# A change to a kernel

A Trainium2 kernel in raw Bass. Each change is traced through the code before it is run; then its result is given, and at the end why.

## The inputs

From the reference program:

~~~python
kernel_name = 'mk_xattn_seq_d4_seqx_r8_47b00c'
~~~

The reference program's inputs, by name, type and shape:

~~~text
x: float32 [16, 56, 256]
ctx_1024: float32 [16, 1500, 128]
pos_1xS: int32 [1, 56]
mask_BxS2_bk0: bool [16, 1500]
mask_BxS_ik0: int32 [16, 56]
L0_xattn_W_mem: float32 [256, 128]
L0_xattn_W_gate: float32 [256, 512]
L0_xattn_b_gate: float32 [256]
L0_xattn_norm_w: float32 [256]
L1_xattn_ln_q_g: float32 [256]
L1_xattn_ln_q_b: float32 [256]
L1_xattn_Wq: float32 [256, 1024]
L1_xattn_Wkv: float32 [128, 2048]
L1_xattn_Wo: float32 [1024, 256]
L1_xattn_attn_gate: float32 [1]
L1_xattn_ln_ff_g: float32 [256]
L1_xattn_ln_ff_b: float32 [256]
L1_xattn_W1: float32 [256, 1024]
L1_xattn_W2: float32 [1024, 256]
L1_xattn_ff_gate: float32 [1]
L2_xattn_ln_in_w: float32 [256]
L2_xattn_ln_post_attn_w: float32 [256]
L2_xattn_ln_post_cross_w: float32 [256]
L2_xattn_v_qkv: float32 [256, 768]
L2_xattn_l_qkv: float32 [256, 768]
L2_xattn_v_dense: float32 [256, 256]
L2_xattn_l_dense: float32 [256, 256]
L2_xattn_cq_w: float32 [256, 128]
L2_xattn_ckv_w: float32 [128, 256]
L2_xattn_cdense_w: float32 [128, 256]
L2_xattn_v_gate: float32 [256, 688]
L2_xattn_v_up: float32 [256, 688]
L2_xattn_v_down: float32 [688, 256]
L2_xattn_l_gate: float32 [256, 688]
L2_xattn_l_up: float32 [256, 688]
L2_xattn_l_down: float32 [688, 256]
L3_xattn_ln_q_g: float32 [256]
L3_xattn_ln_q_b: float32 [256]
L3_xattn_Wq: float32 [256, 1024]
L3_xattn_Wkv: float32 [128, 2048]
L3_xattn_Wo: float32 [1024, 256]
L3_xattn_attn_gate: float32 [1]
L3_xattn_ln_ff_g: float32 [256]
L3_xattn_ln_ff_b: float32 [256]
L3_xattn_W1: float32 [256, 1024]
L3_xattn_W2: float32 [1024, 256]
L3_xattn_ff_gate: float32 [1]
~~~

## The kernel

This version passes the check below. Parts that the changes do not touch are left out, as marked.

~~~python
import numpy as np
import concourse.bass as bass
from concourse import mybir
from concourse.alu_op_type import AluOpType as ALU
from contextlib import ExitStack
F32 = mybir.dt.float32
F32R = mybir.dt.float32r
BF16 = mybir.dt.bfloat16
U8 = mybir.dt.uint8
I32 = mybir.dt.int32
ACT = mybir.ActivationFunctionType
AX = mybir.AxisListType
B, S, D, C, KEYS = 16, 56, 256, 128, 1500
PAD = 64
TOKENS = B * S
NT = TOKENS // 128
TILES = (range(0, 4), range(4, NT))
# ... lines 18 to 36 left out
L0U = B // 2
# ... lines 38 to 52 left out
    def wait_ge(self, sem, value):
        if value > self.most.get(sem.name, 0):
            self.most[sem.name] = value
            self.e.wait_ge(sem, value)
# ... lines 57 to 59 left out
        self.who, self.made, self.emptied = [], [], []
# ... lines 61 to 77 left out
def build(nc, io, out):
    with ExitStack() as ctx:
        def sem(name):
            return ctx.enter_context(nc.semaphore(name))
        def sbuf(name, width, dt=F32, scope=ctx):
            return scope.enter_context(nc.sbuf_tensor(name, [128, width], dt))[:, :]
        psum = [ctx.enter_context(nc.psum_tensor(f"bank{i}", [128, 512], F32)) for i in range(8)]
# ... lines 85 to 94 left out
        ident = sbuf("ident", 128)
# ... lines 96 to 122 left out
        def parts(name, width):
# ... lines 124 to 246 left out
        prod = Products(s_made, {"act": s_emptied_act, "dve": s_emptied_dve})
# ... lines 248 to 254 left out
        s_sc, s_mx, s_nx = sem("s_scores"), sem("s_max"), sem("s_negmax")
# ... lines 256 to 262 left out
        s_flags, s_rope, s_rot, s_rot_sum = sem("s_flags"), sem("s_rope"), sem("s_rotated"), sem("s_rotated_sum")
# ... lines 264 to 277 left out
        s_n_own, s_n_sum, s_n_out, s_n_zero = sem("s_n_own"), sem("s_n_sum"), sem("s_n_out"), sem("s_n_zero")
        s_n_rrc = sem("s_n_recip_rows_out")
# ... lines 280 to 292 left out
        class Norm:
            def __init__(self, kind, g, bias, masked, place, squares):
# ... lines 295 to 298 left out
                self.rows, self.parts = [[], []], [{}, {}]
            def plan(self, h):
                for _ in TILES[h]:
# ... lines 302 to 305 left out
                self.mask.append([row_steps.step() for _ in range(2)] if self.masked else [])
                self.rows[0] += [row_steps.step() for _ in TILES[h]]
                if self.masked:
                    self.rows[1] += [row_act_steps.step() for _ in TILES[h]]
            def turn(self, h, at=None):
                for m in range(2 if self.masked else 1):
                    for k in range(2):
                        self.parts[h][m, k] = prod.take("act" if self.bias else "dve", at)
# ... lines 314 to 324 left out
        q0_prod = [prod.take(either()) for _ in range(2)]
        mc_prod = [prod.take("dve") for _ in range(NT)]
        mcT_prod = {(k, h): prod.take("act") for k in range(2) for h in range(2)}
        gate_prod = [prod.take("dve") for _ in range(NT)]
        sq_steps, l0_var, l0_root, l0_rstd, x_ready = [], [], [], [], []
        class Gated:
            def __init__(self, l):
                self.l = l
                self.q_norm = Norm("layer", f"L{l}_ln_q_g", f"L{l}_ln_q_b", False, [rows_of(XN[:, 0])], None)
                for h in range(2):
                    if l == 1:
                        sq_steps.extend(stat_steps.step() for _ in TILES[h])
# ... lines 337 to 339 left out
                        x_ready.extend(row_steps.step() for _ in TILES[h])
                    self.q_norm.plan(h)
                self.q_norm.turn(0)
            def plan(self):
                self.q_norm.plan_cut(0), self.q_norm.plan_cut(1)
                self.wq_cut = [high_low(w_cut_steps) for _ in range(2)]
                self.q, self.absorbed, self.order = {}, {}, []
                for half in range(2):
                    for j in range(9):
                        if (half, j) == (0, 5):
                            self.q_norm.turn(1)
# ... lines 351 to 360 left out
                self.wo_cut = [high_low(w_cut_steps) for _ in wo_parts]
                self.w1_cut = [high_low(w_cut_steps) for _ in range(2)]
# ... lines 363 to 365 left out
                self.wo = [prod.take("dve") for _ in range(NT - 1)]
# ... lines 367 to 378 left out
                self.down = [prod.take("dve") for _ in range(NT - 1)]
# ... lines 380 to 384 left out
        g1 = Gated(1)
        g1.plan()
        in_norm = g1.next_norm
# ... lines 388 to 393 left out
        cd_prod = [prod.take("dve", t) for t in TILES[0]]
# ... lines 395 to 398 left out
        cd_prod += [prod.take("dve") for _ in TILES[1][:-1]]
        gu_prod, gu_order = {}, []
        for half in range(2):
            for m in range(2):
                for n in range(len(IT)):
                    if (half, m, n) == (0, 0, 2):
                        cd_prod.append(prod.take("dve", 7))
# ... lines 406 to 409 left out
                    gu_order.append(("gu", m, n, half))
                    at = 0 if (half, m, n) == (0, 0, 0) else None
                    gu_prod["gate", m, n, half] = prod.take("act", at)
                    gu_prod["up", m, n, half] = prod.take("dve")
        dn_prod = [prod.take("dve") for _ in range(NT - 1)]
        g3 = Gated(3)
        dn_prod.append(prod.take("dve"))
        g3.plan()
        J = {"q0": 1, "l0": 2, "l1": 3, "l2q": 4, "l3": 5, "l3ff": 6}
        def bank(i):
            return psum[prod.banks[i]]
# ... lines 421 to 426 stand in the diff
                for j, t in enumerate(TILES[h]):
                    on.wait_ge(*n.rows[m][t])
                    x = e.transpose(bank(i)[:, 128 * j:128 * j + 128], n.place[m][t][:, 128 * k:128 * k + 128], ident)
                x.then_inc(s_made, 1)
        def tiles_of(h):
            return slice(TILES[h][0], TILES[h][-1] + 1)
        def dve_rows(e, on, n, h):
            ts = tiles_of(h)
            on.wait_ge(*n.stat[TILES[h][-1]])
            src, eps, scale = ((mean_var[:, ts, 1], 1e-5, 1.0) if n.kind == "layer"
                               else (st[:, 3, ts], 1e-6, 1.0 / D))
            e.tensor_scalar(st[:, 0, ts], src, scale, eps, ALU.mult, ALU.add).then_inc(s_row, 1)
            on.wait_ge(*n.root[h])
            e.reciprocal(st[:, 2, ts], st[:, 1, ts]).then_inc(s_row, 1)
            on.wait_ge(*n.rstd[h])
            if n.masked:
                on.wait_ge(s_flags, 3)
                for m in range(2):
                    e.tensor_tensor(st[:, 4 + m, ts], st[:, 2, ts], expert[:, m, ts], ALU.mult).then_inc(s_row, 1)
# ... lines 446 to 454 left out
        def turned(n, h):
            width = 128 * len(TILES[h])
            for (m, k), i in n.parts[h].items():
                at = 2 + k if n.kind == "layer" else 2 * m + k
                yield i, XT[:, at, 512 * h:512 * h + width], width, k
        def dve_norm_out(e, on, n, h):
            for i, dst, width, k in turned(n, h):
                on.wait_ge(*prod.made[i])
                e.tensor_scalar(dst, bank(i)[:, 0:width], vec(n.g, k), None, ALU.mult).then_inc(s_emptied_dve, 1)
        def act_root(e, on, var, h):
            ts = tiles_of(h)
            on.wait_ge(*var[h])
            e.activation(st[:, 1, ts], st[:, 0, ts], ACT.Sqrt).then_inc(s_root, 1)
# ... lines 468 to 472 left out
        def act_norm_out(e, on, n, h):
            for i, dst, width, k in turned(n, h):
                on.wait_ge(*prod.made[i])
                e.activation(dst, bank(i)[:, 0:width], ACT.Identity, scale=vec(n.g, k),
# ... lines 477 to 481 left out
        def dve_norm_cut(e, on, n, h):
            for i, whole, width, k in turned(n, h):
                on.wait_ge(*prod.emptied[i])
                cols = slice(512 * h, 512 * h + width)
                cut(e, on, n.cut[h][k], XT_r[:, k, cols], XT_r[:, 2 + k, cols], whole)
        def norm_out(on, n, h):
            for i in n.parts[h].values():
                on.wait_ge(*prod.emptied[i])
# ... lines 490 to 504 left out
        def dve_residual(e, on, products, gate, n, tiles):
            for t in tiles:
                i = products[t]
                on.wait_ge(*prod.made[i])
                if gate is None:
                    x = e.tensor_tensor(X[:, t, :], bank(i)[:, 0:D], X[:, t, :], ALU.add)
                else:
                    x = e.scalar_tensor_tensor(X[:, t, :], bank(i)[:, 0:D], gates[:, gate:gate + 1], X[:, t, :],
                                               ALU.mult, ALU.add)
                x.then_inc(s_emptied_dve, 1)
                if n:
                    on.wait_ge(*prod.emptied[i])
# ... lines 517 to 525 left out
        def pe_q0(e, on):
            on.wait_ge(s_w["l0"], 48)
            for half, i in enumerate(q0_prod):
                for k in range(2):
                    x = e.matmul(bank(i)[:, 0:HALF * S], w_mem[:, k, :],
# ... lines 531 to 533 left out
        def out_q0(e, on, me):
            on.wait_ge(s_q0_zeroed, 1)
            for half, i in enumerate(q0_prod):
                empty(e, on, i, me, q0T[:, HALF * half:HALF * half + HALF, 0:S], real(bank(i)[:, 0:HALF * S]),
# ... lines 538 to 552 left out
                    on.wait_ge(s_pv, u - 1)
                for lo, hi in ((0, 112), (112, KP)):
                    e.dma_start(kn0[b % 4][lo:hi, :], ctx_rows[b, lo:hi, :]).then_inc(s_l0_kn[b % 4], 16)
        def pe_l0(e, on):
            for s in range(L0U + 2):
                if s < L0U:
                    for c in range(CH):
                        for n in range(2):
                            b = 2 * s + n
                            on.wait_ge(s_l0_kt[b % 4], 16 * (b // 4 + 1))
                            on.wait_ge(s_mx, 3 * (s - 1) + c + 1)
# ... lines 564 to 569 stand in the diff
                    on.wait_ge(s_l0_ed, u + 1)
                    on.wait_ge(s_ov, u - 1)
                    for n in range(2):
                        b = 2 * u + n
                        on.wait_ge(s_l0_kn[b % 4], 32 * (b // 4 + 1))
                        for k in range(KT):
                            x = e.matmul(psum[6 + u % 2][:, PAD * n:PAD * n + PAD],
                                         kn0[b % 4][0:KP, k * C:(k + 1) * C],
                                         l0_p_T[u % 2][0:KP, k, PAD * n:PAD * n + PAD],
                                         start=(k == 0), stop=(k == KT - 1))
                    x.then_inc(s_pv, 1)
                if 1 <= s <= L0U:
                    u = s - 1
                    on.wait_ge(s_l0_norm, 2 * u + 2)
                    for c in range(CH):
# ... lines 585 to 588 left out
                        for k in range(4):
                            x = e.transpose(psum[3 + c][0:KP, 128 * k:128 * k + 128],
                                            l0_scores[u % 2][:, (4 * c + k) * KP:(4 * c + k + 1) * KP], ident)
                        x.then_inc(s_tr, 1)
            join(e, on, J["l0"])
        def l0_evacuate(e, on, u, c, done):
# ... lines 595 to 597 left out
            src = psum[3 + c][0:KP, :].rearrange("p (k r) -> p k r", k=4)
            x = e.copy(dst, src) if c < 2 else e.tensor_copy(dst, src)
            x.then_inc(done, 1)
        def act_l0(e, on):
            act_l0_keys(e, on, 0)
            act_l0_keys(e, on, 1)
            for s in range(L0U + 1):
                if s < L0U:
# ... lines 606 to 608 left out
                if 2 <= s < L0U:
# ... lines 610 to 614 left out
        def dve_l0(e, on):
            for s in range(L0U + 2):
                if s < L0U:
                    for c in range(CH):
# ... lines 619 to 621 left out
                        e.tensor_tensor_reduce(
                            out=l0_scores[s % 2][:, c * CHK:(c + 1) * CHK], in0=psum[c][:, 0:CHK],
                            in1=l0_zeros[:, c * CHK:(c + 1) * CHK], scale=1.0, scalar=-BIG,
                            op0=ALU.add, op1=ALU.max, accum_out=mx[:, s % 2, c:c + 1]).then_inc(s_mx, 1)
                    on.wait_ge(s_mx, 3 * s + 3)
                    e.tensor_reduce(mx[:, s % 2, 3:4], mx[:, s % 2, 0:3], AX.X, ALU.max,
                                    negate=True).then_inc(s_nx, 1)
                if s >= 2:
                    u = s - 2
                    on.wait_ge(s_pv, u + 1)
                    e.tensor_copy(mcT[:, PAIR * u:PAIR * u + PAIR].rearrange("p (b q) -> p b q", b=2),
                                  psum[6 + u % 2][:, 0:128].rearrange("p (b q) -> p b q", b=2)[:, :, 0:S]
                                  ).then_inc(s_ov, 1)
                if s < L0U:
# ... lines 636 to 640 left out
                if 1 <= s <= L0U:
# ... lines 642 to 645 left out
        def sp_l0_gate(e, on):
# ... lines 647 to 649 left out
            e.dma_start(b_gate, io["b_gate"].to_broadcast([128, D])).then_inc(w, 16)
            e.dma_start(norm_w, io["norm_w"].to_broadcast([128, D])).then_inc(w, 16)
            e.dma_start(X, io["x"]).then_inc(w, 16)
            e.dma_start(vecs, io["vectors"]).then_inc(s_const, 16)
            e.dma_start(gates, io["gates"].to_broadcast([128, 4])).then_inc(s_const, 16)
        def pe_l0_gate(e, on):
            on.wait_ge(s_w["l0b"], 80)
            for t, i in enumerate(mc_prod):
                bank_free(on, i)
                e.matmul(bank(i)[:, 0:D], mcT[:, 128 * t:128 * t + 128], w_memT, start=True,
                         stop=True).then_inc(s_made, 1)
            for (k, h), i in mcT_prod.items():
                bank_free(on, i)
                e.matmul(bank(i)[:, 0:HALF * S], w_memT[:, 128 * k:128 * k + 128],
                         mcT[:, HALF * S * h:HALF * S * (h + 1)], start=True, stop=True).then_inc(s_made, 1)
            for t, i in enumerate(gate_prod):
                bank_free(on, i)
                on.wait_ge(*prod.emptied[mcT_prod[1, 1]])
                for k in range(4):
                    x = e.matmul(bank(i)[:, 0:D], XT[:, k, 128 * t:128 * t + 128], w_gateT[:, k, :],
                                 start=(k == 0), stop=(k == 3))
                x.then_inc(s_made, 1)
        def act_l0_gate(e, on):
            on.wait_ge(s_const, 32)
            e.activation(gates, gates, ACT.Tanh).then_inc(s_gates, 1)
            for (k, h), i in mcT_prod.items():
                empty(e, on, i, "act", tokens(XT, 2 + k, h), bank(i)[:, 0:HALF * S], 1.0)
            for t, i in enumerate(gate_prod):
                on.wait_ge(*prod.emptied[i])
                e.activation(fused[:, t, :], fused[:, t, :], ACT.Sigmoid).then_inc(s_sig, 1)
        def pool_l0_gate(e, on):
            on.wait_ge(s_w["l0b"], 80)
            for t in range(NT):
                on.wait_ge(*prod.emptied[mc_prod[t]])
# ... lines 684 to 687 left out
        def dve_l0_gate(e, on):
            on.wait_ge(s_w["l0b"], 80)
            for t, i in enumerate(mc_prod):
                empty(e, on, i, "dve", mc_nat[:, t, :], bank(i)[:, 0:D], 1.0)
            def gate(t):
                i = gate_prod[t]
                on.wait_ge(*prod.made[i])
                e.tensor_tensor(fused[:, t, :], bank(i)[:, 0:D], b_gate, ALU.add).then_inc(s_emptied_dve, 1)
# ... lines 696 to 700 left out
            def normed(h):
                ts = tiles_of(h)
                on.wait_ge(*sq_steps[TILES[h][-1]])
                e.tensor_scalar(st[:, 0, ts], st[:, 3, ts], 1.0 / D, 1e-6, ALU.mult, ALU.add).then_inc(s_row, 1)
                on.wait_ge(*l0_root[h])
                e.reciprocal(st[:, 2, ts], st[:, 1, ts]).then_inc(s_row, 1)
                on.wait_ge(*l0_rstd[h])
                for t in TILES[h]:
# ... lines 709 to 711 left out
                    dve_stats(e, on, g1.q_norm, t)
# ... lines 713 to 731 left out
        def pe_queries(e, on, g):
            norm_out(on, g.q_norm, 0)
            on.wait_ge(s_w[f"l{g.l}a"], 32)
            for kind, *at in g.order:
# ... lines 736 to 749 left out
                else:
# ... lines 751 to 753 left out
                    on.wait_ge(*prod.emptied[g.q[j, half]])
# ... lines 755 to 836 left out
        def sp_cross(e, on, x, first):
# ... lines 838 to 846 left out
            def mask(b):
                if b:
                    on.wait_ge(*x.mask(b - 1))
                e.dma_start(mask_raw, io["mask"][b:b + 1, :].to_broadcast([128, KEYS])).then_inc(s_ml, 16)
# ... lines 851 to 857 left out
        def pe_cross(e, on, x, gated):
            last = gated.absorbed[7, 1, 1]
            product_in = {prod.banks[i]: i for i in range(last - 7, last + 1)}
            def bank_empty(k):
                on.wait_ge(*prod.emptied[product_in[k]])
# ... lines 863 to 922 left out
        def act_cross(e, on, x):
            for s in range(U + 1):
                u = s - 1
                if u >= 0:
# ... lines 927 to 930 left out
                    for c in range(CH):
                        on.wait_ge(*x.transposed(u, c))
                        e.copy(PTs[0][g % 2][0:KP, 4 * c:4 * c + 4, lo:lo + 128],
                               psum[3 + c][0:KP, :].rearrange("p (k r) -> p k r", k=4)).then_inc(s_eh, 1)
                    if units_of(g)[-1] == u:
# ... lines 936 to 939 left out
                        e.copy(inverse[g % 2][:, 0:n], psum[6 + g % 2][:, 0:n]).then_inc(s_in, 1)
# ... lines 941 to 944 left out
        def dve_cross(e, on, x):
            def maxima(u):
# ... lines 947 to 952 left out
                for c in range(CH):
                    on.wait_ge(*x.scores(u, c))
                    e.tensor_tensor_reduce(
                        out=SB[u % 2][:, c * CHK:(c + 1) * CHK], in0=psum[c][:, 0:CHK],
                        in1=mb[:, c * CHK:(c + 1) * CHK], scale=1.0, scalar=-BIG,
                        op0=ALU.add, op1=ALU.max, accum_out=mx[:, u % 4, c:c + 1]).then_inc(s_mx, 1)
# ... lines 959 to 988 left out
        def pool_cross(e, on, x, gated):
# ... lines 990 to 1010 left out
            def q(g):
                us, b = units_of(g), g // NG
                lo, n = 128 * (us[0] % RT), 128 * len(us)
                for h in range(lo // S, (lo + n - 1) // S + 1):
                    on.wait_ge(*prod.emptied[gated.absorbed[h // 2, b // HALF, h % 2]])
# ... lines 1016 to 1047 left out
        def pe_gated(e, on, g, after):
# ... lines 1049 to 1055 left out
            def values_out(t):
                for half in halves(t):
                    on.wait_ge(*prod.emptied[g.value[7, half]])
# ... lines 1059 to 1099 left out
        def act_gated(e, on, g, after):
            for (j, half), i in g.value.items():
                on.wait_ge(*prod.made[i])
                e.copy(tokens(ao_high, j, half), bank(i)[:, 0:HALF * S]).then_inc(s_ao_high, 1)
# ... lines 1104 to 1106 left out
            for (j, half), i in g.up.items():
# ... lines 1108 to 1115 left out
                e.activation(tokens(ao_high, j, half), bank(i)[:, 0:HALF * S], ACT.Gelu).then_inc(s_emptied_act, 1)
            if after:
                join(e, on, after)
        def dve_gated(e, on, g, after):
# ... lines 1120 to 1132 left out
            for (j, half), i in g.up.items():
# ... lines 1134 to 1136 left out
                on.wait_ge(*prod.emptied[i])
# ... lines 1138 to 1163 left out
        def sp_experts(e, on):
            e.dma_start(types, io["types"]).then_inc(s_types, 16)
            e.dma_start(pos[0:S, :], io["pos"].to_broadcast([S, S])).then_inc(s_types, 16)
# ... lines 1167 to 1172 left out
            on.wait_ge(*prod.made[g1.up[7, 1]])
# ... lines 1174 to 1178 left out
        def sp_l2a(e, on):
            on.wait_ge(*prod.made[g1.down[NT - 1]])
# ... lines 1181 to 1184 left out
        def dve_flags(e, on):
# ... lines 1186 to 1193 left out
            e.tensor_scalar(onehot[0:S, :].rearrange("p (b q) -> p b q", b=B),
                            posf[0:S, :].rearrange("p (o q) -> p o q", o=1).to_broadcast([S, B, S]),
                            tidx[0:S, 0:1], None, ALU.is_equal).then_inc(s_rope, 1)
        def dve_rope(e, on, i):
            on.wait_ge(*prod.made[i])
            e.tensor_copy(rope, bank(i)[:, 0:NT * 2 * HD2].rearrange("p (t c) -> p t c", t=NT)
                          ).then_inc(s_emptied_dve, 1)
        def pe_rope(e, on, i):
            bank_free(on, i)
            on.wait_ge(s_types, 128)
            on.wait_ge(s_rope, 2)
            for t in range(NT):
                x = e.matmul(bank(i)[:, 2 * HD2 * t:2 * HD2 * (t + 1)], onehot[0:S, 128 * t:128 * t + 128],
# ... lines 1207 to 1212 left out
        PAIRS = B // 2
        FRONT = NT + 4
        def front_bank(k):
            return psum[(prod.banks[in_norm.parts[0][0, 0]] + k) % 8]
        F_DENSE, F_QK, F_TURN, F_VAL, F_SCORES, F_WEIGHTS = 0, 1, 2, 3, 4, 6
        def pe_front(e, on):
            norm_out(on, in_norm, 0)
            on.wait_ge(s_w["l2q"], 64)
            def queries_keys(t):
                on.wait_ge(s_rot, 3 * t)
                if t == TILES[1][0]:
                    norm_out(on, in_norm, 1)
                for k in range(4):
                    x = e.matmul(front_bank(F_QK)[:, :], XT[:, k, 128 * t:128 * t + 128], wqkv[:, k, 0:2 * D],
                                 start=(k == 0), stop=(k == 3))
                x.then_inc(s_qk, 1)
            def values(p):
                on.wait_ge(s_sco, p - 2)
                on.wait_ge(s_val_out, 4 * p)
                for b in range(2):
                    at = PAIR * p + S * b
                    for k in range(4):
                        wv = wqkv[:, k, 2 * D:3 * D].rearrange("p (j h c) -> p h j c", h=2, c=HD2)
                        for hh in range(2):
                            x = e.matmul(front_bank(F_VAL)[64 * hh:64 * hh + S, 128 * b:128 * b + 128],
                                         XT[:, k, at:at + S], wv[:, hh], start=(k == 0), stop=(k == 3))
                x.then_inc(s_val, 1)
            def turn(t):
                on.wait_ge(s_rot_sum, t + 1)
                on.wait_ge(s_turned_out, t)
                for k in range(4):
                    x = e.transpose(front_bank(F_TURN)[:, 128 * k:128 * k + 128],
                                    rotA[t % 2][:, 128 * k:128 * k + 128], ident)
                x.then_inc(s_turned, 1)
            def scores(p):
                if p == 0:
                    on.wait_ge(*prod.emptied[g1.down[NT - 1]])
                    norm_out(on, in_norm, 1)
                if p == PAIRS - 1:
# ... lines 1252 to 1254 left out
                for k in range(2):
                    for b in range(2):
                        at = PAIR * p + S * b
                        x = e.matmul(front_bank(F_SCORES + k)[64 * b:64 * b + 64, 0:HALF_ROWS],
                                     QKT[:, k, at:at + 64], KB[p % 2][:, b, k, :], start=True, stop=True)
                x.then_inc(s_ssc, 1)
            def weights(p):
                on.wait_ge(s_s2, 3 * p + 3)
                on.wait_ge(s_scp, 2 * p)
                for j in range(8):
                    x = e.transpose(front_bank(F_WEIGHTS + j // 4)[:, 128 * (j % 4):128 * (j % 4) + 128],
                                    SS_flat[p % 2][:, 128 * j:128 * j + 128], ident)
                x.then_inc(s_stp, 1)
            def sums(p):
                on.wait_ge(s_scp, 2 * p + 2)
                on.wait_ge(s_val_out, 4 * min(p + 3, PAIRS))
                on.wait_ge(s_sco, p)
                for b in range(2):
                    for j in range(8):
                        at = 64 * (2 * (j // 4) + b)
                        x = e.matmul(front_bank(F_VAL)[32 * (j % 4):32 * (j % 4) + 32, at:at + S],
# ... lines 1276 to 1278 left out
            def dense(t):
                on.wait_ge(s_sco, (128 * t + 127) // PAIR + 1)
                on.wait_ge(s_res, 2 * t)
                for k in range(2):
                    both = wden.rearrange("p (m k) n -> p k m n", k=2)
                    x = e.matmul(front_bank(F_DENSE)[:, :].rearrange("p (m n) -> p m n", m=2),
                                 OT[:, k, 128 * t:128 * t + 128], both[:, k], start=(k == 0), stop=(k == 1))
                x.then_inc(s_den, 1)
            for s in range(FRONT):
                if 1 <= s <= NT:
                    turn(s - 1)
                if s < NT:
                    queries_keys(s)
                if s == TILES[1][0] - 1:
                    norm_out(on, in_norm, 1)
                if s < PAIRS:
# ... lines 1295 to 1300 stand in the diff
                    scores(s - 1)
                if s == PAIRS + 1:
                    on.wait_ge(s_rot, 3 * NT)
                    on.wait_ge(s_turned_out, NT)
                    pe_transposes(e, on, cross_norm, 0)
                if 2 <= s < PAIRS + 2:
                    sums(s - 2)
                if s >= 4:
                    dense(s - 4)
            on.wait_ge(s_w["l2a"], 48)
            on.wait_ge(s_s1, 4 * PAIRS - 2)
            on.wait_ge(s_sco, PAIRS)
            on.wait_ge(s_scp, 2 * PAIRS)
            for half, i in enumerate(cq_prod):
# ... lines 1315 to 1317 left out
                bank_free(on, i)
                for k in range(2):
                    x = e.matmul(bank(i)[:, 0:HALF * S], wcq[:, k, :], tokens(XT, k, half),
# ... lines 1321 to 1323 left out
        def act_front(e, on):
# ... lines 1325 to 1327 left out
            for s in range(PAIRS + 2):
                if 1 <= s <= NT:
                    t = s - 1
                    on.wait_ge(s_turned, t + 1)
                    e.copy(QKT[:, :, 128 * t:128 * t + 128],
                           front_bank(F_TURN)[:, :].rearrange("p (k n) -> p k n", k=4)).then_inc(s_turned_out, 1)
# ... lines 1334 to 1337 left out
                if s == PAIRS + 1:
                    act_root(e, on, cross_norm.var, 0)
                if s < PAIRS:
                    on.wait_ge(s_val, s + 1)
                    for b in range(2):
                        for hh in range(2):
                            half = slice(64 * hh, 64 * hh + S)
                            e.copy(VB[half, 2 * s + b, :, HD2 * hh:HD2 * hh + HD2],
                                   front_bank(F_VAL)[half, 128 * b:128 * b + 128]
                                   .rearrange("p (j c) -> p j c", j=8)).then_inc(s_val_out, 1)
                if s >= 2:
# ... lines 1349 to 1351 left out
                    for n in range(2):
                        e.copy(ST[p % 2][:, 4 * n:4 * n + 4, :],
                               front_bank(F_WEIGHTS + n)[:, :].rearrange("p (j r) -> p j r", j=4)).then_inc(s_scp, 1)
                    on.wait_ge(s_scx, p + 1)
                    e.copy(OT[:, :, PAIR * p:PAIR * p + PAIR].rearrange("p k (b q) -> p k b q", b=2),
                           front_bank(F_VAL)[:, 0:256].rearrange("p (k b q) -> p k b q", k=2, b=2)[:, :, :, 0:S]
# ... lines 1358 to 1360 left out
        def self_spread(ap):
            return ap.rearrange("p (h o) -> p h o", o=1).to_broadcast([128, HEADS, S])
        def dve_front(e, on):
            on.wait_ge(s_back, 3)
            qk = front_bank(F_QK)[:, :].rearrange("p (h c) -> p h c", c=HD2)
            def turn_table(t, lo, n):
                return rope[:, t, lo:lo + n].rearrange("p (o c) -> p o c", o=1).to_broadcast([128, 32, n])
            def rotate(t):
                on.wait_ge(s_qk, t + 1)
                on.wait_ge(s_turned, t - 1)
                e.tensor_tensor(rotA[t % 2].rearrange("p (h c) -> p h c", c=HD2), qk, turn_table(t, 0, HD2),
                                ALU.mult).then_inc(s_rot, 1)
                for d in range(2):
                    e.tensor_tensor(
# ... lines 1375 to 1377 left out
                        ALU.mult).then_inc(s_rot, 1)
            def shift(t):
# ... lines 1380 to 1382 left out
                for k in range(2):
                    e.tensor_tensor(
                        SS[t % 2][:, 8 * k:8 * k + 8, 0:S],
                        front_bank(F_SCORES + k)[:, 0:HALF_ROWS].rearrange("p (h q) -> p h q", h=8),
                        causal.rearrange("p (o q) -> p o q", o=1).to_broadcast([128, 8, S]),
# ... lines 1388 to 1400 left out
            def residual(t):
                on.wait_ge(s_den, t + 1)
                for m in range(2):
                    on.wait_ge(s_res, 2 * t + m)
                    e.scalar_tensor_tensor(X[:, t, :], front_bank(F_DENSE)[:, D * m:D * m + D], expert[:, m, t:t + 1],
# ... lines 1406 to 1408 left out
            for s in range(FRONT):
                if 2 <= s < PAIRS + 2:
# ... lines 1411 to 1415 left out
                if 1 <= s <= PAIRS:
                    shift(s - 1)
                if s == PAIRS + 1:
# ... lines 1419 to 1423 left out
            for half, i in enumerate(cq_prod):
                if half:
                    dve_norm_out(e, on, cross_norm, 1)
                empty(e, on, i, "dve", cqT[:, HALF * S * half:HALF * S * (half + 1)], bank(i)[:, 0:HALF * S],
                      CHD ** -0.5)
            join(e, on, J["l2q"])
        def pool_front(e, on):
            on.wait_ge(*prod.made[g1.down[NT - 1]])
            e.memset(QKT[:, :, TOKENS:TOKENS + 8], 0.0).then_inc(s_pad, 1)
            for s in range(PAIRS + 1):
                if s:
# ... lines 1435 to 1437 left out
                    for k in range(2):
                        for b in range(2):
                            at = PAIR * p + S * b
                            e.tensor_tensor(
                                KB[p % 2][:, b, k, :].rearrange("p (h q) -> p h q", h=8),
                                QKT[:, 2 + k, at:at + S].rearrange("p (o q) -> p o q", o=1).to_broadcast([128, 8, S]),
                                head16.rearrange("p (h o) -> p h o", o=1).to_broadcast([128, 8, S]),
                                ALU.mult).then_inc(s_sq, 1)
                if s < NT:
                    on.wait_ge(s_rot, 3 * s + 3)
                    e.tensor_tensor(rotA[s % 2], rotA[s % 2], rotB[s % 2], ALU.add).then_inc(s_rot_sum, 1)
            join(e, on, J["l2q"])
        SLOTS = 6 * B
        QUADS = 2 * B
        def n_prod_bank(b, i):
            return psum[i] if b == 0 else psum[7 - i % 2]
        def n_prod_out(b, i):
            return (s_n_prod_act, 5 * b + (4 if i == 3 else 5)) if i in (3, 5) else (
                s_n_prod_dve, 4 * b + min(i, 3) + 1)
# ... lines 1457 to 1491 left out
        def pe_narrow(e, on):
            def product(b, i):
                at_bank = n_prod_bank(b, i)
                on.wait_ge(s_n_ctx[b % 2], 16 * (b // 2 + 1))
                if b >= 1 and i >= 2:
                    on.wait_ge(*n_prod_out(b, i - 2))
                elif b >= 2:
                    on.wait_ge(*n_prod_out(b - 1, 4 + i))
# ... lines 1500 to 1503 left out
                if i < 3:
                    m = e.matmul(at_bank[:, 0:CHK], wck, KT2[b % 2][:, i * CHK:(i + 1) * CHK], start=True, stop=True)
                else:
                    for k in range(4):
                        at = (4 * (i - 3) + k) * KP
                        m = e.matmul(at_bank[0:KP, C * k:C * k + C], KT2[b % 2][:, at:at + KP], wcv,
                                     start=True, stop=True)
                m.then_inc(s_n_prod, 1)
            def scores(s):
                b, hh, c = s // 6, s % 6 // 3, s % 3
                on.wait_ge(s_n_q, 3 * b + 3)
                on.wait_ge(*n_prod_out(b, c))
                for r in range(4):
                    if s:
                        on.wait_ge(*n_maximum(s - 1, r))
                    else:
                        on.wait_ge(*n_prod_out(0, r))
# ... lines 1521 to 1525 left out
            def scores_pass(b, hh, c, r, i, j):
                rows = slice(32 * r, 32 * r + 32)
                return e.matmul(psum[r][0:PAIR, 0:CHK], n_qs[i][b % 2][rows, PAIR * hh:PAIR * hh + PAIR],
                                CK[j][b % 2][rows, c * CHK:(c + 1) * CHK],
                                start=(i + j == 0), stop=(i == 1))
            def fill(quad, t):
                r, x = t // 3, t % 3
                on.wait_ge(*n_exp(quad, r))
                ahead = 12 * quad + t - 2
                if ahead >= 0:
                    on.wait_ge(*n_fill_out(ahead // 12, ahead % 12))
                else:
                    on.wait_ge(*n_prod_out(0, 4 + t))
                for k in range(4):
                    at = (4 * x + k) * KP
                    m = e.transpose(psum[4 + t % 2][0:KP, PAIR * k:PAIR * k + PAIR],
                                    n_unit(quad, r)[0:PAIR, at:at + KP], ident[0:PAIR, 0:PAIR])
                m.then_inc(s_n_tr, 1)
            def sums(b, lo):
                n_fills(on, 2 * b, 11)
                n_fills(on, 2 * b + 1, 11)
                on.wait_ge(*n_prod_out(b, 3 + lo // 4))
                if lo == 0:
                    on.wait_ge(*n_prod_out(min(b + 2, B - 1), 5))
                    on.wait_ge(s_n_own, b)
                for k in range(lo, lo + 2):
                    for r in range(4):
                        m = e.matmul(psum[6][32 * r:32 * r + 32, 0:QUAD], CV[b % 3][0:KP, k, 32 * r:32 * r + 32],
# ... lines 1554 to 1556 left out
            def recip_T(b):
                on.wait_ge(s_n_rc, 2 * b + 2)
                on.wait_ge(*n_prod_out(min(b + 2, B - 1), 4))
                e.transpose(psum[7][0:8, 0:PAIR], n_rc[0:PAIR, b % 2, :],
                            ident[0:PAIR, 0:PAIR]).then_inc(s_n_rt, 1)
            def recip_rows(b):
                on.wait_ge(s_n_rtc, b + 1)
                for i in range(2):
                    m = e.matmul(psum[7][:, 384:384 + S], pick[0:8, i, :], n_rcT[0:8, i * S:i * S + S],
                                 start=(i == 0), stop=(i == 1))
                m.then_inc(s_n_rr, 1)
            on.wait_ge(s_w["l2a"], 48)
            for i in range(6):
                product(0, i)
            for s in range(SLOTS + 7):
                quad, ts = n_fills_of(s)
                made, (b, lo) = n_products_of(s), n_sums_of(s)
                if s < SLOTS:
                    scores(s)
                if s == SLOTS:
                    for r, t in enumerate(TILES[0]):
                        on.wait_ge(*n_maximum(SLOTS - 1, r))
# ... lines 1579 to 1586 stand in the diff
                        sums(b, lo + 2 * half)
                if 10 <= s and (s - 10) % 6 == 0 and b < B:
                    recip_T(b)
                if 10 <= s and (s - 10) % 6 == 1 and b < B:
                    recip_rows(b)
                if s == SLOTS + 4:
                    pe_transposes(e, on, post_norm, 0)
                if s == SLOTS + 5:
                    n_fills(on, QUADS - 1, 11)
                    for t in TILES[1][:-1]:
                        pe_cd(e, on, t)
# ... lines 1598 to 1624 left out
        def n_fill(e, on, quad, t):
# ... lines 1626 to 1630 left out
            src = psum[4 + t % 2][0:KP, 0:4 * PAIR].rearrange("p (k n) -> p k n", k=4)
# ... lines 1632 to 1635 left out
        def act_narrow(e, on):
# ... lines 1637 to 1645 left out
            for s in range(SLOTS + 7):
                done = s // 3 - 1
                quad, ts = n_fills_of(s)
                if 0 <= done < QUADS:
                    exp(done, (0, 2, 3)[s % 3])
                if 0 <= quad < QUADS:
                    for t in ts[0:3]:
# ... lines 1653 to 1657 left out
                if s == SLOTS + 3:
                    act_masked_rows(e, on, post_norm, 0)
                b, lo = n_sums_of(s)
                if b < B and lo == 0:
                    on.wait_ge(s_n_rt, b + 1)
                    on.wait_ge(s_n_rr, b)
                    e.copy(n_rcT[0:8, :], psum[7][0:8, 0:PAIR]).then_inc(s_n_rtc, 1)
        def dve_narrow(e, on):
            def maxima(s):
                quad, c = s // 3, s % 3
                for r in range(4):
# ... lines 1669 to 1674 left out
                    e.tensor_tensor_reduce(
                        out=n_unit(quad, r)[0:PAIR, c * CHK:(c + 1) * CHK], in0=psum[r][0:PAIR, 0:CHK],
# ... lines 1677 to 1688 left out
            def output(b):
                on.wait_ge(s_n_pv, b + 1)
                own = n_own.rearrange("p (h q) -> p h q", h=4)
                e.tensor_tensor(own, psum[6][:, 0:QUAD].rearrange("p (h q) -> p h q", h=4),
                                head4.rearrange("p (h o) -> p h o", o=1).to_broadcast([128, 4, S]),
# ... lines 1694 to 1702 left out
            for s in range(SLOTS + 7):
                quad, ts = n_fills_of(s)
# ... lines 1705 to 1708 left out
                if s < SLOTS:
# ... lines 1710 to 1712 left out
                if 0 <= quad < QUADS:
                    n_fill(e, on, quad, ts[3])
                for b, i in n_products_of(s)[1:]:
                    dve_product_out(e, on, b, i)
                if s >= SLOTS and late_residuals[s - SLOTS]:
                    on.wait_ge(*n_filled(n_last_in(2) // 4, 3 * (n_last_in(2) % 4) + 2))
                    dve_residual(e, on, cd_prod, None, post_norm, late_residuals[s - SLOTS])
                if s == SLOTS + 3:
                    dve_rows(e, on, post_norm, 0)
                if s == SLOTS + 5:
                    dve_norm_out(e, on, post_norm, 0)
                b, lo = n_sums_of(s)
                if b < B and lo == 8:
                    on.wait_ge(s_n_rr, b + 1)
                    on.wait_ge(s_n_out, b)
                    e.tensor_copy(n_rows, psum[7][:, 384:384 + S]).then_inc(s_n_rrc, 1)
            output(B - 1)
        def pool_narrow(e, on):
            e.memset(n_zeros, 0.0).then_inc(s_n_zero, 1)
            for b in range(B):
                if b:
                    on.wait_ge(s_n_q, 3 * b)
                e.tensor_tensor(
                    n_q.rearrange("p (h q) -> p h q", h=4),
                    cqT[:, S * b:S * b + S].rearrange("p (o q) -> p o q", o=1).to_broadcast([128, 4, S]),
                    head4.rearrange("p (h o) -> p h o", o=1).to_broadcast([128, 4, S]), ALU.mult).then_inc(s_n_q, 1)
# ... lines 1739 to 1745 left out
        def sp_l2b(e, on):
            on.wait_ge(s_n_pv, B - 1)
            on.wait_ge(*n_filled(n_last_in(2) // 4, 3 * (n_last_in(2) % 4) + 2))
            for m, x in enumerate("vl"):
                for n, name in enumerate(("gate", "up")):
                    at = 4 * m + 2 * n
                    e.dma_start(wgu[:, at:at + 2, :],
                                io[f"L2_{x}_{name}"].rearrange("(k p) n -> p k n", p=128)).then_inc(s_w[f"l2{x}"], 16)
# ... lines 1754 to 1758 left out
        def pe_cd(e, on, t):
            i = cd_prod[t]
            bank_free(on, i)
            on.wait_ge(s_n_out, (128 * t + 127) // S + 1)
            e.matmul(bank(i)[:, 0:D], cxT[:, 128 * t:128 * t + 128], wcd, start=True, stop=True).then_inc(s_made, 1)
        def pe_mlp(e, on):
            norm_out(on, post_norm, 0)
            for kind, *at in gu_order:
# ... lines 1767 to 1777 left out
                for a, name in enumerate(("gate", "up")):
                    i = gu_prod[name, m, n, half]
                    bank_free(on, i)
                    for k in range(2):
                        x = e.matmul(bank(i)[0:rows, 0:HALF * S], wgu[:, 4 * m + 2 * a + k, i0:i0 + rows],
# ... lines 1783 to 1786 left out
            for t, i in enumerate(dn_prod):
                if t == NT - 1:
                    pe_transposes(e, on, g3.q_norm, 0)
                for half in halves(t):
                    on.wait_ge(*prod.emptied[gu_prod["up", 1, last, half]])
                bank_free(on, i)
                for m in range(2):
                    for n, (_, rows) in enumerate(IT):
                        x = e.matmul(bank(i)[:, 0:D], HT[0:rows, 6 * m + n, 128 * t:128 * t + 128],
# ... lines 1796 to 1798 left out
        def act_mlp(e, on):
            for kind, *at in gu_order:
                if kind == "cd":
                    act_masked_rows(e, on, post_norm, 1)
                elif kind == "gu":
# ... lines 1804 to 1807 left out
                    e.activation(tokens(HT[0:rows], 6 * m + n, half), bank(i)[0:rows, 0:HALF * S],
                                 ACT.Silu).then_inc(s_emptied_act, 1)
            act_root(e, on, g3.q_norm.var, 0)
            act_norm_out(e, on, g3.q_norm, 0)
            act_root(e, on, g3.q_norm.var, 1)
        def dve_mlp(e, on):
            dve_residual(e, on, cd_prod, None, post_norm, TILES[1][:-1])
            for kind, *at in gu_order:
# ... lines 1816 to 1818 left out
                if kind == "cd":
                    dve_residual(e, on, cd_prod, None, post_norm, TILES[1][-1:])
# ... lines 1821 to 1827 left out
                on.wait_ge(*prod.emptied[gu_prod["gate", m, n, half]])
                e.tensor_tensor(dst, bank(i)[0:rows, 0:HALF * S], dst, ALU.mult).then_inc(s_emptied_dve, 1)
            dve_residual(e, on, dn_prod, None, g3.q_norm, TILES[0])
            dve_rows(e, on, g3.q_norm, 0)
            dve_residual(e, on, dn_prod, None, g3.q_norm, TILES[1][:-1])
            dve_norm_cut(e, on, g3.q_norm, 0)
            dve_residual(e, on, dn_prod, None, g3.q_norm, TILES[1][-1:])
            dve_rows(e, on, g3.q_norm, 1)
        def sync(e):
# ... lines 1837 to 1840 left out
            e.dma_start(ident, io["ident"]).then_inc(w, 16)
# ... lines 1842 to 1856 left out
            on.wait_ge(*prod.made[gu_prod["up", 1, len(IT) - 1, 1]])
            sp_gated_a(e, on, 3)
            sp_cross(e, on, layers[1], False)
            sp_wo(e, on, layers[1], 3)
            on.wait_ge(s_join, ENGINES * J["l3"])
            sp_gated_b(e, on, 3)
            on.wait_ge(s_join, ENGINES * J["l3ff"])
            e.dma_start(out, X).then_inc(s_out, 16)
            on.wait_ge(s_out, 16)
        def tensor(e):
            on = Passed(e)
# ... lines 1868 to 1874 stand in the diff
            pe_gated(e, on, g1, None)
            pe_front(e, on)
            pe_narrow(e, on)
            pe_mlp(e, on)
            pe_queries(e, on, g3)
            pe_cross(e, on, layers[1], g3)
            join(e, on, J["l3"])
            pe_gated(e, on, g3, J["l3ff"])
        def scalar(e):
            on = Passed(e)
            out_q0(e, on, "act")
# ... lines 1886 to 1888 left out
            act_root(e, on, g1.q_norm.var, 0)
            act_norm_out(e, on, g1.q_norm, 0)
            act_root(e, on, l0_var, 1)
            act_root(e, on, g1.q_norm.var, 1)
            out_queries(e, on, g1, "act")
            act_cross(e, on, layers[0])
            join(e, on, J["l1"])
            act_gated(e, on, g1, None)
# ... lines 1897 to 1903 left out
        def vector(e):
# ... lines 1905 to 1908 left out
            out_queries(e, on, g1, "dve")
            dve_cross(e, on, layers[0])
            join(e, on, J["l1"])
            dve_gated(e, on, g1, None)
# ... lines 1913 to 1919 left out
        def gpsimd(e):
# ... lines 1921 to 1923 left out
            pool_wq(e, on, g1)
            pool_l0_gate(e, on)
            pool_cross(e, on, layers[0], g1)
            join(e, on, J["l1"])
            pool_gated(e, on, g1, None)
# ... lines 1929 to 1942 left out
def kernel(**inputs):
# ... lines 1944 to 1954 left out
    a = {
# ... lines 1956 to 1965 left out
        "vectors": np.ascontiguousarray(np.concatenate(
            [g[n.replace("_", "_xattn_", 1)].reshape(2, 128).T for n in VECTORS], axis=1)),
        "gates": np.concatenate([g[f"L{l}_xattn_{n}_gate"] for l in (1, 3) for n in ("attn", "ff")])
                   .reshape(1, 4),
        "ident": np.eye(128, dtype=np.float32),
# ... lines 1971 to 1980 left out
    for l in (1, 3):
        for n in ("Wq", "Wkv", "Wo", "W1", "W2"):
            a[f"L{l}_{n}"] = g[f"L{l}_xattn_{n}"]
# ... lines 1984 to 1995 left out
~~~

## The check

Each version is built for the chip and then run in the instruction-level simulator with its race detector on. The run must end, and the outputs must be finite and agree with the reference within bounds. A version can fail by a data race, a semaphore race, a deadlock, NaN or inf, wrong values, a read of memory that it has not written, or a refusal by the build. The simulator fills memory that was never written with NaN and refuses most reads of bytes that still belong to an earlier tile.

## Change 1, to the kernel above

~~~diff
--- before.py
+++ after.py
@@ -421,6 +421,11 @@
         def bank_free(on, i):
             if prod.ahead[i] is not None:
                 on.wait_ge(*prod.emptied[prod.ahead[i]])
+        def pe_fill_in(e, at_bank, times, copies=4):
+            for _ in range(times):
+                e.matmul(at_bank[:, 0:128 * copies].rearrange("p (o n) -> p o n", o=copies), ident,
+                         ident.rearrange("p (o n) -> p o n", o=1).to_broadcast([128, copies, 128]),
+                         start=True, stop=True)
         def pe_transposes(e, on, n, h):
             for (m, k), i in n.parts[h].items():
                 bank_free(on, i)
@@ -564,6 +569,9 @@
                             x = e.matmul(psum[c][64 * n:64 * n + 64, 0:CHK], q0T_flat[:, PAD * b:PAD * b + PAD],
                                          kt0[b % 4][:, c * CHK:(c + 1) * CHK], start=True, stop=True)
                         x.then_inc(s_sc, 1)
+                if s >= L0U:
+                    on.wait_ge(s_mx, 3 * L0U)
+                    pe_fill_in(e, psum[0], L0U + 2 - s)
                 if s >= 2:
                     u = s - 2
                     on.wait_ge(s_l0_ea, 2 * u + 2)
@@ -1295,6 +1303,9 @@
                     values(s)
                 if s == 0:
                     pe_transposes(e, on, in_norm, 1)
+                if NT <= s < PAIRS + 2:
+                    on.wait_ge(s_rot, 3 * NT)
+                    pe_fill_in(e, front_bank(F_QK), (2, 4, 4)[s - NT])
                 if 2 <= s < PAIRS + 2:
                     weights(s - 2)
                 if 1 <= s <= PAIRS:
@@ -1579,8 +1590,11 @@
                         pe_cd(e, on, t)
                 for half in range(2):
                     if 0 <= quad < QUADS:
-                        fill(quad, ts[2 * half])
-                        fill(quad, ts[2 * half + 1])
+                        for t in ts[2 * half:2 * half + 2]:
+                            fill(quad, t)
+                            if s > SLOTS:
+                                on.wait_ge(*n_prod_out(B - 1, 4))
+                                pe_fill_in(e, psum[7][:, 128:384], 1, 2)
                     if made:
                         product(*made[half])
                     if b < B:
@@ -1868,7 +1882,11 @@
             pe_q0(e, on)
             pe_l0(e, on)
             pe_l0_gate(e, on)
+            bank_free(on, g1.q_norm.parts[0][0, 0])
+            pe_fill_in(e, bank(g1.q_norm.parts[0][0, 0]), 8)
             pe_transposes(e, on, g1.q_norm, 0)
+            bank_free(on, g1.q[0, 0])
+            pe_fill_in(e, bank(g1.q[0, 0]), 2)
             pe_queries(e, on, g1)
             pe_cross(e, on, layers[0], g1)
             join(e, on, J["l1"])
~~~

### Trace

1. The diff, hunk by hunk.
 - `pe_fill_in` is new. It issues `times` matmuls, stationary `ident`, moving `ident` broadcast to `[128, copies, 128]`, output `at_bank[:, 0:128*copies]`, `start=True, stop=True`, with no increment.
 - `pe_l0`: for `s >= L0U`, wait `s_mx >= 3*L0U`, then fill `psum[0]` `L0U+2-s` times.
 - `pe_front`: for s from `NT` to `PAIRS+1`, wait `s_rot >= 3*NT`, then fill `front_bank(F_QK)` 2, 4, 4 times.
 - `pe_narrow`: the two `fill` calls become a loop. When `s > SLOTS`, each is followed by a wait on `n_prod_out(B - 1, 4)` and one fill-in of `psum[7][:, 128:384]`.
 - `tensor`: 8 fill-ins in the bank of `g1.q_norm.parts[0][0, 0]` and 2 in that of `g1.q[0, 0]`, each after `bank_free`.

2. Operands. `ident` is F32 `[128,128]`. The moving side is 4 x 128 = 512 columns and the output 512 fp32 = 2048 bytes, exactly one bank. With `copies=2` the output is columns 128 to 383, inside bank 7. Both operands are in SBUF and the output in PSUM. A broadcast source adds only a zero step. `ident` is first read earlier: the transposes of `pe_l0` at s=1 use it before the first fill-in at s=8. The operands are legal and written.

3. `pe_l0`. L0U = 8, so s=8 gives 2 fill-ins and s=9 gives 1. Does DVE still read `psum[0]`? Each DVE step increments `s_mx` three times from `in0=psum[c]`, so 24 means that s=7 is fully read. Can 24 be reached? DVE at s=7 needs the scores that PE issued at s=7. Before that, its step s=6 waits `s_pv >= 5`, made by PE at s=6. Nothing there needs PE at s=8. Later DVE reads in this phase come from `psum[6 + u % 2]`, and the evacuations from `psum[3 + c]`. The next product in bank 0 is a PE matmul behind the fill-in, and matmuls complete in program order. This place is ordered.

4. `pe_front`. NT = 7 and PAIRS = 8, so s = 7, 8, 9 index the tuple at 0, 1, 2. The bank is read by `rotate(t)`, three increments of `s_rot` each, so 21 covers t=6. Could the wait block? At s=7 `turn(6)` already waits `s_rot_sum >= 7`, and Pool gives the seventh only after `on.wait_ge(s_rot, 3 * s + 3)` = 21. The new wait adds nothing that could close a cycle. `pe_transposes(e, on, cross_norm, 0)` at s=9 comes after that step's fill-in on PE. Scores use offsets 4 and 5, weights 6 and 7, values 3, dense 0, turn 2, so offset 1 is idle. No fault here.

5. `tensor`. For both banks `bank_free` waits for the emptying of the previous product in the bank. The real products follow on PE with `start=True` or as transposes and are read only after `made`. `pe_queries` would need the same emptying before its first product, so the earlier wait asks for nothing made later. Both places close on `on.wait_ge(*prod.emptied[prod.ahead[i]])`.

6. `pe_narrow`, who uses bank 7. Products of b >= 1 with even i use `psum[7 - i % 2]` = bank 7. `recip_T` writes `psum[7][0:8, 0:PAIR]`, copied out by ACT. `recip_rows` writes `psum[7][:, 384:384 + S]`, copied out by DVE in `e.tensor_copy(n_rows, psum[7][:, 384:384 + S]).then_inc(s_n_rrc, 1)`. The fill-in columns 128 to 383 overlap neither by bytes. The Trainium skill's PSUM page says that two engines on the same bank and quadrant collide even at disjoint columns, a PE write against a VectorE read included. Each access therefore needs ordering by bank.

7. Timing of the slots. SLOTS = 6*16 = 96. `recip_T` runs when (s-10)%6 is 0 and `recip_rows` when it is 1. `sums` covers 4 of k per step, and ACT acts at `lo == 0`, DVE at `lo == 8`. The body of `n_sums_of` is left out. These conditions, 12 values of k and the last s = 102 agree with lo = 0, 4, 8 at s = 10+6b, 11+6b, 12+6b. For b=14: T at s=94, rows at s=95, the DVE copy of the rows at s=96. For b=15: 100, 101, 102. Quad 31 is transposed at s = 97, 98, 99, since `sums(15)` at s=100 needs it complete.

8. Is the DVE copy of b=14 ordered before the first fill-in at s=97? The new wait is `n_prod_out(15, 4)`. `recip_T(13)` at s=88 already waited on it, so `Passed` drops it, and it says nothing of `s_n_rrc`. `fill(31, 0)` waits `n_exp(31, 0)`, which rests on maxima up to s=95, and `n_fill_out(30, 10)`, which is ACT's, since DVE takes only `ts[3]`. The first fill-in can follow at once.
 DVE at s=96 does `n_fill(30, 11)`, then possibly a late residual, and only then waits `s_n_rr >= 15` and `s_n_out >= 14` and copies from bank 7.
 `fill(31, 1)` waits `n_fill_out(30, 11)`, a DVE increment, but one that precedes the copy in DVE's own stream. `fill(31, 2)` and `fill(31, 3)` wait on ACT's evacuations. DVE's (31, 3) is first required at `fill(31, 5)`, s=98. So all four fill-ins of s=97 are unordered with that copy.

9. Could another PE wait at s=96 or 97 cover it? `pe_cd` for t up to 3 waits `s_n_out >= 511//56 + 1 = 10`. `sums(14, 8)` waits on fills of quads 28 and 29 and on product copies. The `lo == 0` waits, `s_n_own` among them, come next at s=100. `recip_T(15)` waits `s_n_rc >= 32`, also at s=100. The left-out lines inside `product` cannot help, because no product of b=15 remains to be made at s=97. What the diff shows from line 1579 onward is `pe_cd`, the fills and the product call. The ACT side closes: its read of bank 7 for b=14 is ordered by `s_n_rtc >= 15` in `recip_rows(14)`.

10. Values. Does `start=True` spoil an accumulation in bank 7? It clears bits and not data. `recip_rows` issues its two matmuls back to back, with the next group at s=101, after the last fill-in. By bytes nothing is overwritten, so the damage is the bank collision and not arithmetic.

11. Weighing. Hunks 2, 3 and 5 are ordered by waits on the last reader. The narrow hunk guards bank 7 only by the old product copy, and misses DVE's row copy of b=14, which DVE issues late in s=96. PE has little to do between. The missing order exists on every schedule, though the overlap in time is only likely. The remaining doubt is the hidden schedule helper and whether the detector works by bank. The forecast is a PSUM bank conflict in bank 7 between a PE fill-in and the DVE `tensor_copy` into `n_rows`.

Verdict before the run: it fails with a data race (chance of passing: 27 in 100).

### Result

The version failed with a data race.

~~~text
PsumBankConflict: PSUM bank conflict (core 0): DVE READ(bank7) and the earlier PE WRITE(bank7) both use PSUM bank 7, partitions 0-31, and nothing orders them: the earlier instruction is PE instruction #9348 and engine DVE is only synchronized with PE instructions through #9330.
Prior Instruction I-17549 :  PE Matmult out=[dt.float32@bank7_set+128:[[512, 128], [1, 256]]] in=[dt.float32@ident_set:[[128, 128], [0, 2], [1, 128]], dt.float32@ident_set:[[128, 128], [1, 128]]] start_tensor_calc=True stop_tensor_calc=True tile_size=(128, 128) tile_position=(0, 0) 
Current Instruction I-28317 : DVE TensorCopy wait:S[s_n_out]>=14 out=[dt.float32@n_recip_rows_set:[[56, 128], [1, 56]]] in=[dt.float32@bank7_set+384:[[512, 128], [1, 56]]]  update:S[s_n_recip_rows_out]++1
~~~

## Trying a fix

Step 8 found this. DVE I-28317, still carrying its wait `s_n_out` >= 14, is the row copy of b=14; PE #9348 is a narrow fill-in of bank 7 columns 128 to 383. DVE stands at PE #9330. The repair can supply the fifteenth `s_n_rrc` increment before the fill-ins.

~~~diff
--- before.py
+++ after.py
@@ -1595,4 +1595,5 @@
                             if s > SLOTS:
                                 on.wait_ge(*n_prod_out(B - 1, 4))
+                                on.wait_ge(s_n_rrc, B - 1)
                                 pe_fill_in(e, psum[7][:, 128:384], 1, 2)
                     if made:
~~~

Copies of b = 0 to 14 give `s_n_rrc` 15 = `B - 1`, so the wait puts every narrow fill-in behind the last row copy before s=102. Deadlock is the new risk, through left-out DVE lines of s=96. The message shows that copy synchronized only through PE #9330, before #9348, so it needs nothing that PE issues after the new wait. A second fault in a hidden line remains possible, but a pass is likely. Chance of passing: 88 in 100.

The patched version passed the check.

The pass confirms that the added order removes the conflict and that the wait can be met; the patched version was not run on a chip. The patch cures the fault and keeps all the fill-ins. It gives up the overlap of the first narrow fill-in with DVE's step 96, since PE now waits for that row copy. That this holds for s = 97 to 99 rests on a schedule inferred around left-out lines. No hunk was tested alone.

## Why change 1 failed

The rule is that of the Trainium skill's PSUM page: two engines in one bank and quadrant at once raise `PSUM_COLLISION`, even at disjoint columns, and the reader mostly gets wrong data. A chip would be harmed whenever the two overlap in time (not run).

Before the change, the next PE write of bank 7 was `recip_T(15)` at s=100. It stood behind `fill(31, 5)`, which waits for DVE's evacuation of (31, 3), issued after the copy.

The trace in hindsight. The forecast before the run was right. Step 8 decided it with its remark that the new wait "says nothing of `s_n_rrc`", and the message bears out the bank, both engines and b=14.

Recounted: the product wait is `s_n_prod_dve` >= 4*15+3+1 = 64. Besides the four fill-ins of s=97, the one after `fill(31, 4)` at s=98 was likely open too: of the evacuations that call waits only for that of (31, 2), which is ACT's. In the patched version the one wait stands before the first of them and so covers both steps.

Step 7 inferred the schedule with `n_sums_of` left out, and steps 8 and 9 leaned on hidden parts of the fill and product code. The result settles step 11's doubt whether the detector works by bank.

To carry over. When filler matmuls are added to a PSUM bank, list ScalarE's and VectorE's accesses, reads and writes, to that bank in the 32-partition quadrants that the filler writes, disjoint columns included. Check that each one is ordered before the filler or after it; a wait for an older product's evacuation need not cover them all.
